# A change to a kernel

A Trainium2 kernel in Tile for eight cores. Each change is traced through the code before it is run; then its result is given, and at the end why.

## The inputs

From the reference program:

~~~python
kernel_name = 'mk_conv_seq_d1_conv_nhwc512_e2e14b'
_drawn_inputs = setup_float32
def setup_float32(seed: int = 0):
    np.random.seed(seed)
    _w = jnp.asarray
    def _rec_inputs():
        import jax
        import jax.numpy as jnp
        _gk = jax.random.key(0)
        x = 7.22e-05 + 1 * jax.random.normal(jax.random.fold_in(_gk, 1), (16, 32, 32, 512), jnp.float32)
        return x
    x = _rec_inputs()
    def _L0_conv_setup():
        import jax, jax.numpy as jnp
        import numpy as np
        GROUPS = 32
        EPS = 0.001
        def group_norm(x, gamma, beta):
            B, H, W, C = x.shape
            g = GROUPS
            xg = x.reshape(B, H, W, g, C // g)
            mean = jnp.mean(xg, axis=(1, 2, 4), keepdims=True)
            var = jnp.var(xg, axis=(1, 2, 4), keepdims=True)
            xn = (xg - mean) * jax.lax.rsqrt(var + EPS)
            xn = xn.reshape(B, H, W, C)
            return xn * gamma + beta
        key = jax.random.key(0)
        ks = jax.random.split(key, 8)
        B, H, W, C = (16, 32, 32, 512)
        s = C ** (-0.5)
        return {'x': jax.random.normal(ks[0], (B, H, W, C), jnp.float32), 'gamma': jnp.ones((C,), jnp.float32), 'beta': jnp.zeros((C,), jnp.float32), 'wq': jax.random.normal(ks[1], (C, C), jnp.float32) * s, 'bq': jnp.zeros((C,), jnp.float32), 'wk': jax.random.normal(ks[2], (C, C), jnp.float32) * s, 'bk': jnp.zeros((C,), jnp.float32), 'wv': jax.random.normal(ks[3], (C, C), jnp.float32) * s, 'bv': jnp.zeros((C,), jnp.float32), 'wp': jax.random.normal(ks[4], (C, C), jnp.float32) * s, 'bp': jnp.zeros((C,), jnp.float32), 'index': 0}
    _L0_conv_all = _L0_conv_setup()
    _L0_conv_in = {k: v for k, v in _L0_conv_all.items() if k in ('gamma', 'beta', 'wq', 'bq', 'wk', 'bk', 'wv', 'bv', 'wp', 'bp', )}
    del _L0_conv_all
    return {
        "x": x,
        "L0_conv_gamma": _L0_conv_in["gamma"],
        "L0_conv_beta": _L0_conv_in["beta"],
        "L0_conv_wq": _L0_conv_in["wq"],
        "L0_conv_bq": _L0_conv_in["bq"],
        "L0_conv_wk": _L0_conv_in["wk"],
        "L0_conv_bk": _L0_conv_in["bk"],
        "L0_conv_wv": _L0_conv_in["wv"],
        "L0_conv_bv": _L0_conv_in["bv"],
        "L0_conv_wp": _L0_conv_in["wp"],
        "L0_conv_bp": _L0_conv_in["bp"],
    }
def setup_float32(seed=0):
    import zlib
    import numpy as np
    out = dict(_drawn_inputs(seed))
    spreads = {'L0_conv_gamma': (1.0, 0.2),
     'L0_conv_beta': (0.0, 0.1),
     'L0_conv_bq': (0.0, 0.8),
     'L0_conv_bk': (0.0, 0.8),
     'L0_conv_bv': (0.0, 0.1),
     'L0_conv_bp': (0.0, 0.1)}
    factors = {}
    for name, (base, spread) in spreads.items():
        noise = np.random.default_rng([zlib.crc32(name.encode()), seed]).standard_normal(out[name].shape)
        drawn = base * np.exp(spread * noise) if base else spread * noise
        out[name] = jnp.asarray(drawn.astype(out[name].dtype))
    for name, factor in factors.items():
        out[name] = (out[name] * factor).astype(out[name].dtype)
    return out
def setup_inputs():
    return {k: jnp.asarray(v).astype(jnp.bfloat16) for k, v in setup_float32(0).items()}
~~~

## The kernel

This version passes the check below.

~~~python
import ml_dtypes
import numpy as np
import concourse.bass as bass
import concourse.tile as tile
from concourse import mybir
from concourse.libnrt import (
    PhysicalAddress,
    get_dma_mask_from_physical,
    logical_to_physical_core_id,
)
BF = mybir.dt.bfloat16
F32 = mybir.dt.float32
ACTF = mybir.ActivationFunctionType
OP = mybir.AluOpType
ENG = mybir.EngineType
N_CORES = 8
NB = 2
N = 1024
C = 512
KT = 4
NT = 8
EPS = 0.001
QB = 256
NQ = N // QB
HC = C // 2
PW = HC // 2 + 2
def input_shard_spec():
    row4 = (("core_a", "core_b"), None)
    return {
        "x": (("core_a", "core_b", "hbm"), None, None, None),
        "L0_conv_wq": row4,
        "L0_conv_wv": row4,
        "L0_conv_wk": ("hbm", None),
        "L0_conv_wp": (None, "hbm"),
        "L0_conv_bp": ("hbm",),
    }
def kernel(tc, ins, outs):
    nc = tc.nc
    x = ins["x"].rearrange("b h w c -> b (h w) c")
    out = outs[0].rearrange("b h w c -> b (h w) c")
    out_v = out.rearrange("(r b) (p j) c -> b p r j c", b=NB, j=NT)
    PE = nc.tensor
    V = nc.vector
    S = nc.scalar
    G = nc.gpsimd
    groups = [list(range(N_CORES))]
    scale = float(C) ** -0.5
    with (
        tc.tile_pool(name="const", bufs=1) as cp,
        tc.tile_pool(name="big", bufs=1) as bp,
        tc.tile_pool(name="recv", bufs=1) as rp,
        tc.tile_pool(name="work", bufs=2) as wk_,
        tc.tile_pool(name="small", bufs=2) as sp,
        tc.tile_pool(name="psA", bufs=3, space=bass.MemoryType.PSUM) as psA,
        tc.tile_pool(name="psT", bufs=2, space=bass.MemoryType.PSUM) as psT,
        tc.tile_pool(name="psO", bufs=2, space=bass.MemoryType.PSUM) as psO,
        tc.tile_pool(name="psS", bufs=1, space=bass.MemoryType.PSUM) as psS,
        tc.manual_schedule(engines={ENG.PE}),
    ):
        ident = cp.tile([128, 128], BF, name="ident")
        ident_f = cp.tile([128, 128], F32, name="ident_f")
        grpm = cp.tile([128, 128], F32, name="grpm")
        ident_d = nc.inline_tensor(np.eye(128).astype(ml_dtypes.bfloat16), name="ident_c")
        identf_d = nc.inline_tensor(np.eye(128, dtype=np.float32), name="identf_c")
        grp_d = nc.inline_tensor(
            np.kron(np.eye(8), np.full((16, 16), 1.0 / 16)).astype(np.float32), name="grp_c"
        )
        wq_sh = cp.tile([128, C], BF, name="wq_sh")
        wk_sh = cp.tile([128, 2, C], BF, name="wk_sh")
        wv_sh = cp.tile([128, C], BF, name="wv_sh")
        wp_sh = cp.tile([128, KT, HC], BF, name="wp_sh")
        x_sb = [bp.tile([128, NT, C], BF, name=f"x_sb{b}") for b in range(NB)]
        x_src = [x[b].rearrange("(p j) c -> p j c", j=NT) for b in range(NB)]
        nc.scalar.dma_start(ident[:], ident_d[:])
        nc.sync.dma_start(wk_sh[:], ins["L0_conv_wk"].rearrange("(i p) d -> p i d", p=128))
        nc.sync.dma_start(wq_sh[:], ins["L0_conv_wq"][:, :])
        for q in range(4):
            nc.sync.dma_start(x_sb[0][:, 2 * q : 2 * q + 2], x_src[0][:, 2 * q : 2 * q + 2])
        nc.sync.dma_start(wv_sh[:], ins["L0_conv_wv"][:, :])
        nc.sync.dma_start(wp_sh[:], ins["L0_conv_wp"].rearrange("(k p) d -> p k d", p=128))
        for q in range(2):
            nc.sync.dma_start(x_sb[1][:, 4 * q : 4 * q + 4], x_src[1][:, 4 * q : 4 * q + 4])
        vecs = {}
        for v, n in (("bq", KT), ("gamma", KT), ("beta", KT), ("bv", KT), ("bp", 2)):
            vecs[v] = cp.tile([128, n], BF, name=f"vec_{v}")
        nc.gpsimd.dma_start(vecs["bq"][:], ins["L0_conv_bq"].rearrange("(k p) -> p k", p=128))
        nc.gpsimd.dma_start(grpm[:], grp_d[:])
        for v in ("gamma", "beta", "bv", "bp"):
            nc.gpsimd.dma_start(vecs[v][:], ins[f"L0_conv_{v}"].rearrange("(k p) -> p k", p=128))
        nc.scalar.dma_start(ident_f[:], identf_d[:])
        ones_f = cp.tile([128, 1], F32, name="ones_f")
        V.memset(ones_f[:], 1.0)
        ones_b = cp.tile([128, 1], BF, name="ones_b")
        V.memset(ones_b[:], 1.0)
        negh = cp.tile([128, KT], F32, name="negh")
        V.memset(negh[:], -0.5)
        payA = cp.tile([128, PW], F32, name="payA")
        payM = cp.tile([128, PW], F32, name="payM")
        GA32 = cp.tile([128, N_CORES, PW], F32, name="GA")
        GM32 = cp.tile([128, N_CORES, PW], F32, name="GM")
        GA = GA32[:].rearrange("p r w -> p (r w)").bitcast(BF).rearrange("p (r w) -> p r w", r=N_CORES)
        GM = GM32[:].rearrange("p r w -> p (r w)").bitcast(BF).rearrange("p (r w) -> p r w", r=N_CORES)
        wqT = cp.tile([128, KT, 128], BF, name="wqT")
        wkT = cp.tile([128, KT, HC], BF, name="wkT")
        wvT = cp.tile([128, KT, 128], BF, name="wvT")
        def tr128(dst, src):
            pt = psA.tile([128, KT, 128], BF, name="pa")
            for k in range(KT):
                PE.transpose(pt[:, k], src[:, k * 128 : (k + 1) * 128], ident[:])
            S.copy(dst, pt[:])
        def product(pay, lT, r):
            pa = psA.tile([128, HC], F32, name="pa")
            for k in range(KT):
                PE.matmul(pa[:], lT[:, k], r[:, k], start=(k == 0), stop=(k == KT - 1))
            V.tensor_copy(pay[:, : HC // 2].bitcast(BF), pa[:])
        def vec_product(w, v):
            pu = psS.tile([128, 2], F32, name="pg")
            for i in range(2):
                for k in range(KT):
                    PE.matmul(
                        pu[:, i : i + 1], w[:, k, i * 128 : (i + 1) * 128],
                        v[:, k : k + 1], start=(k == 0), stop=(k == KT - 1),
                    )
            return pu
        for i in range(2):
            tr128(wkT[:, :, i * 128 : (i + 1) * 128], wk_sh[:, i])
        tr128(wqT[:], wq_sh[:])
        product(payA, wqT, wkT)
        pu = vec_product(wkT, vecs["bq"])
        V.tensor_copy(payA[:, HC // 2 :], pu[:])
        xT = [bp.tile([128, KT, N], BF, name=f"xT{b}") for b in range(NB)]
        xnT = [bp.tile([128, KT, N], BF, name=f"xnT{b}") for b in range(NB)]
        def transpose_x(b, q):
            pt = psT.tile([128, KT, 2, 128], BF, name="pt")
            for jj in range(2):
                for ct in range(KT):
                    PE.transpose(
                        pt[:, ct, jj], x_sb[b][:, 2 * q + jj, ct * 128 : (ct + 1) * 128], ident[:]
                    )
            S.copy(
                xT[b][:, :, q * 256 : (q + 1) * 256],
                pt[:].rearrange("p k j n -> p k (j n)"),
            )
        gram = psO.tile([128, KT, 128], F32, name="po")
        sums = psO.tile([128, KT], F32, name="po")
        for q in range(4):
            transpose_x(0, q)
            for j in (2 * q, 2 * q + 1):
                for ct in range(KT):
                    blk = x_sb[0][:, j, ct * 128 : (ct + 1) * 128]
                    PE.matmul(gram[:, ct], blk, blk, start=(j == 0 and ct == 0),
                              stop=(j == NT - 1), skip_group_check=True)
                    PE.matmul(sums[:, ct : ct + 1], blk, ones_b[:],
                              start=(j == 0 and ct == 0), stop=(j == NT - 1),
                              skip_group_check=True)
        me0 = sp.tile([128, 2, KT], F32, name="me")
        junk = sp.tile([128, 128], F32, name="junk", bufs=1)
        for ct in range(KT):
            V.scalar_tensor_tensor(
                junk[:], gram[:, ct], 1.0 / N, ident_f[:], OP.mult, OP.mult,
                accum_out=me0[:, 1, ct : ct + 1],
            )
        V.tensor_scalar(me0[:, 0], sums[:], 1.0 / N, None, OP.mult)
        gam_f = cp.tile([128, KT], F32, name="gam_f")
        bet_f = cp.tile([128, KT], F32, name="bet_f")
        def finish_norm(b, me):
            pg = psS.tile([128, 2, KT], F32, name="pg")
            PE.matmul(pg[:], grpm[:], me[:], start=True, stop=True)
            gm = sp.tile([128, 2, KT], F32, name="gm")
            V.tensor_copy(gm[:], pg[:])
            m2 = sp.tile([128, KT], F32, name="m2")
            V.tensor_tensor(m2[:], gm[:, 0], gm[:, 0], OP.mult)
            ve = sp.tile([128, KT], F32, name="ve")
            V.scalar_tensor_tensor(ve[:], gm[:, 1], EPS, m2[:], OP.add, OP.subtract)
            rs = sp.tile([128, KT], F32, name="rs")
            G.tensor_tensor(rs[:], ve[:], negh[:], OP.pow)
            sc = sp.tile([128, KT], F32, name="sc")
            V.tensor_tensor(sc[:], rs[:], gam_f[:], OP.mult)
            nb = sp.tile([128, KT], F32, name="nb")
            V.tensor_tensor(nb[:], gm[:, 0], sc[:], OP.mult)
            V.tensor_tensor(nb[:], bet_f[:], nb[:], OP.subtract)
            for ct in range(KT):
                V.tensor_scalar(
                    xnT[b][:, ct], xT[b][:, ct], sc[:, ct : ct + 1], nb[:, ct : ct + 1],
                    OP.mult, OP.add,
                )
        V.tensor_copy(gam_f[:], vecs["gamma"][:])
        V.tensor_copy(bet_f[:], vecs["beta"][:])
        finish_norm(0, me0)
        tr128(wvT[:], wv_sh[:])
        product(payM, wvT, wp_sh)
        pc = vec_product(wp_sh, vecs["bv"])
        bp_f = cp.tile([128, 2], F32, name="bp_f")
        V.tensor_copy(bp_f[:], vecs["bp"][:])
        V.tensor_tensor(payM[:, HC // 2 :], pc[:], bp_f[:], OP.add)
        with tc.collective(
            replica_groups=groups, shared_outs=[GA32[:], GM32[:]], sems=2,
            alternate_barrier_sems=True,
        ) as cc:
            incA = cc.remote_dma_broadcast_einops(
                GA32[:], payA[:], remote_sem=cc.sems[0], repeat="R p f -> S p R f"
            )
            incM = cc.remote_dma_broadcast_einops(
                GM32[:], payM[:], remote_sem=cc.sems[1], repeat="R p f -> S p R f"
            )
            cc.wait_inc(cc.sems[0], incA, acquire=[GA32[:]])
            cc.wait_inc(cc.sems[1], incM, acquire=[GM32[:]])
        for q in range(4):
            transpose_x(1, q)
        crow = cp.tile([128, C], F32, name="crow")
        def make_crow():
            cb = cp.tile([128, KT, 128], F32, name="cb")
            pcr = psA.tile([128, C], F32, name="pa")
            for ct in range(KT):
                src = GM32[:, ct // 2, HC // 2 + ct % 2 : HC // 2 + ct % 2 + 1]
                V.tensor_copy(cb[:, ct], src.broadcast_to([128, 128]))
            for ct in range(KT):
                PE.matmul(pcr[:, ct * 128 : (ct + 1) * 128], cb[:, ct], ident_f[:],
                          start=True, stop=True)
            V.tensor_copy(crow[:], pcr[:])
        def project_t(b):
            tT = wk_.tile([128, KT, N], BF, name="tT")
            for h in range(2):
                for ct in range(KT):
                    pa = psA.tile([128, 512], F32, name="pa")
                    for k in range(KT):
                        PE.matmul(
                            pa[:], GA[:, 2 * k + ct // 2, (ct % 2) * 128 : (ct % 2) * 128 + 128],
                            xnT[b][:, k, h * 512 : (h + 1) * 512],
                            start=(k == 0), stop=(k == KT - 1),
                        )
                    u = GA32[:, ct // 2, HC // 2 + ct % 2 : HC // 2 + ct % 2 + 1]
                    S.activation(
                        tT[:, ct, h * 512 : (h + 1) * 512], pa[:], ACTF.Identity, bias=u
                    )
            return tT
        def project_v(b):
            vv = wk_.tile([128, NT, C], BF, name="vv")
            for m in range(NT):
                pa = psA.tile([128, 512], F32, name="pa")
                for k in range(KT):
                    PE.matmul(
                        pa[:].rearrange("p (h c) -> p h c", h=2),
                        xnT[b][:, k, m * 128 : (m + 1) * 128],
                        GM[:, 2 * k : 2 * k + 2, :HC],
                        start=(k == 0), stop=(k == KT - 1),
                    )
                V.tensor_tensor(vv[:, m], pa[:], crow[:], OP.add)
            return vv
        l_all = cp.tile([128, NB * NT], F32, name="l_all")
        rl = cp.tile([128, NB * NT], F32, name="rl")
        def scores(b, q, tT):
            PT = wk_.tile([128, NT, QB], BF, name="PT", bufs=3)
            acc = wk_.tile([128, QB], F32, name="acc")
            for m in range(NT):
                pa = psA.tile([128, QB], F32, name="pa")
                for k in range(KT):
                    PE.matmul(
                        pa[:], xnT[b][:, k, m * 128 : (m + 1) * 128],
                        tT[:, k, q * QB : (q + 1) * QB],
                        start=(k == 0), stop=(k == KT - 1),
                    )
                S.activation(PT[:, m], pa[:], ACTF.Exp, scale=scale)
                if m == 1:
                    V.tensor_tensor(acc[:], PT[:, 0], PT[:, 1], OP.add)
                elif m > 1:
                    V.tensor_tensor(acc[:], acc[:], PT[:, m], OP.add)
            return PT, acc
        stages = {}
        def pv(b, q, i, PT, acc, vv, send, ch):
            j = q * 2 + i
            js, n = ch
            if i == 0:
                pl = psS.tile([128, 2], F32, name="pg")
                for ii in range(2):
                    PE.matmul(
                        pl[:, ii : ii + 1], acc[:, ii * 128 : (ii + 1) * 128], ones_f[:],
                        start=True, stop=True,
                    )
                V.tensor_copy(l_all[:, b * NT + j : b * NT + j + 2], pl[:])
                V.reciprocal(
                    rl[:, b * NT + j : b * NT + j + 2], l_all[:, b * NT + j : b * NT + j + 2]
                )
            if j == js:
                stages["t"] = wk_.tile([128, 2, C], BF, name="stage", bufs=3)
            stage = stages["t"]
            po = psO.tile([128, C], F32, name="po")
            for m in range(NT):
                PE.matmul(
                    po[:], PT[:, m, i * 128 : (i + 1) * 128], vv[:, m],
                    start=(m == 0), stop=(m == NT - 1),
                )
            V.scalar_tensor_tensor(
                stage[:, j - js], po[:], rl[:, b * NT + j : b * NT + j + 1], x_sb[b][:, j],
                OP.mult, OP.add,
            )
            if j == js + n - 1:
                send(js, n, stage)
        recv = [rp.tile([128, N_CORES - 1, 2, C], BF, name=f"recv{i}") for i in range(NT // 2)]
        def sender(cc, b, slot_of):
            def send(js, n, stage):
                ch = slot_of[js]
                dst = recv[js // 2]
                lo = js % 2
                for arm in tc.SwitchCoreId([ENG.Pool, ENG.SP], n=512):
                    rank = arm.logical % N_CORES
                    base = arm.logical - rank
                    root = PhysicalAddress.from_phys(
                        logical_to_physical_core_id(base, arm.node_id_4, trn_type="TRN2")
                    )
                    if rank == 0:
                        inc = 0
                        for r in range(1, N_CORES):
                            src = logical_to_physical_core_id(
                                base + r, arm.node_id_4, trn_type="TRN2"
                            )
                            inc += get_dma_mask_from_physical(src, root.phys).bit_count()
                        nc.sync.dma_start(out_v[b, :, 0, js : js + n], stage[:, :n])
                        cc.wait_entry_barrier(synchronizes=[])
                        cc.wait_inc(cc.sems[ch], inc, acquire=[dst[:, :, lo : lo + n]])
                        nc.sync.dma_start(out_v[b, :, 1:, js : js + n], dst[:, :, lo : lo + n])
                    else:
                        mask = get_dma_mask_from_physical(arm.pa.phys, root.phys)
                        cc.remote_dma(
                            dst[:, rank - 1, lo : lo + n], stage[:, :n], remote_sem=cc.sems[ch],
                            pid=root.pnc, routing_id=root.rid, dma_engine_mask=mask,
                        )
            return send
        def chunks(b):
            sizes = [2, 2, 2, 2] if b == 0 else [2, 2, 2, 1, 1]
            starts = np.cumsum([0] + sizes[:-1]).tolist()
            return {j: (s, n) for s, n in zip(starts, sizes) for j in range(s, s + n)}, {
                s: i for i, s in enumerate(starts)
            }
        tT = {0: project_t(0)}
        blocks = {}
        def sc(b, q):
            blocks[b, q] = scores(b, q, tT[b])
        sc(0, 0)
        make_crow()
        vv = {0: project_v(0)}
        me1 = sp.tile([128, 2, KT], F32, name="me")
        for ct in range(KT):
            st = sp.tile([128, 2, 6], F32, name="st")
            for h in range(2):
                V.bn_stats(st[:, h], xT[1][:, ct, h * 512 : (h + 1) * 512])
            mv = sp.tile([128, 2], F32, name="mv")
            V.bn_aggr(mv[:], st[:])
            V.tensor_copy(me1[:, 0, ct : ct + 1], mv[:, 0:1])
            V.scalar_tensor_tensor(
                me1[:, 1, ct : ct + 1], mv[:, 0:1], mv[:, 0:1], mv[:, 1:2], OP.mult, OP.add
            )
        for b in range(NB):
            ch_of, slot_of = chunks(b)
            with tc.collective(
                replica_groups=groups, shared_outs=[r[:] for r in recv], sems=len(slot_of),
                alternate_barrier_sems=True,
            ) as cc:
                send = sender(cc, b, slot_of)
                def out_tile(q, i):
                    PT, acc = blocks[b, q]
                    pv(b, q, i, PT, acc, vv[b], send, ch_of[2 * q + i])
                sc(b, 1)
                out_tile(0, 0)
                out_tile(0, 1)
                sc(b, 2)
                if b == 0:
                    finish_norm(1, me1)
                out_tile(1, 0)
                out_tile(1, 1)
                if b == 0:
                    sc(b, 3)
                    out_tile(2, 0)
                    out_tile(2, 1)
                    tT[1] = project_t(1)
                    out_tile(3, 0)
                    out_tile(3, 1)
                    sc(1, 0)
                    vv[1] = project_v(1)
                else:
                    out_tile(2, 0)
                    sc(b, 3)
                    out_tile(2, 1)
                    out_tile(3, 0)
                    out_tile(3, 1)
~~~

## The check

Each version is built for the chip and then run in the instruction-level simulator with its race detector on. The run must end, and the outputs must be finite and agree with the reference within bounds. A version can fail by a data race, a semaphore race, a deadlock, NaN or inf, wrong values, a read of memory that it has not written, or a refusal by the build. The simulator fills memory that was never written with NaN and refuses most reads of bytes that still belong to an earlier tile. Tile gives a tile its slot at its first write; tiles of one tag take their slots in the order in which the code first writes them, while other ready work may be reordered; a deadlock over slots is found when the kernel is built. The race detector takes semaphore waits and drains, with what follows from them, as order. Queue order serves between TensorE's matmuls and transposes, except in the row-tile case below; on another engine it does not order a compute instruction's write after an earlier compute instruction's read, whatever the distance. It also counts as data races, when nothing orders them, two engines on one PSUM bank and 32-partition quadrant, reads included; two matmuls from different row tiles of one tiling mode into one bank and quadrant; and two Pool instructions in which different Q7 cores both read or both write the same 16 partitions, the cores being counted from each operand's start partition. A wait on an engine's compute instruction covers its earlier compute instructions. Most reads of SBUF or PSUM bytes last written under another tensor's name are refused, padding included.

## Change 1, to the kernel above

~~~diff
--- before.py
+++ after.py
@@ -55,7 +55,7 @@
         tc.tile_pool(name="psT", bufs=2, space=bass.MemoryType.PSUM) as psT,
         tc.tile_pool(name="psO", bufs=2, space=bass.MemoryType.PSUM) as psO,
         tc.tile_pool(name="psS", bufs=1, space=bass.MemoryType.PSUM) as psS,
-        tc.manual_schedule(engines={ENG.PE}),
+        tc.manual_schedule(),
     ):
         ident = cp.tile([128, 128], BF, name="ident")
         ident_f = cp.tile([128, 128], F32, name="ident_f")
@@ -71,29 +71,34 @@
         wp_sh = cp.tile([128, KT, HC], BF, name="wp_sh")
         x_sb = [bp.tile([128, NT, C], BF, name=f"x_sb{b}") for b in range(NB)]
         x_src = [x[b].rearrange("(p j) c -> p j c", j=NT) for b in range(NB)]
+        warm = cp.tile([128, 512], BF, name="warm")
+        V.memset(warm[:], 0.0)
+        nc.sync.dma_start(wk_sh[:], ins["L0_conv_wk"].rearrange("(i p) d -> p i d", p=128))
         nc.scalar.dma_start(ident[:], ident_d[:])
-        nc.sync.dma_start(wk_sh[:], ins["L0_conv_wk"].rearrange("(i p) d -> p i d", p=128))
         nc.sync.dma_start(wq_sh[:], ins["L0_conv_wq"][:, :])
         for q in range(4):
             nc.sync.dma_start(x_sb[0][:, 2 * q : 2 * q + 2], x_src[0][:, 2 * q : 2 * q + 2])
-        nc.sync.dma_start(wv_sh[:], ins["L0_conv_wv"][:, :])
-        nc.sync.dma_start(wp_sh[:], ins["L0_conv_wp"].rearrange("(k p) d -> p k d", p=128))
-        for q in range(2):
-            nc.sync.dma_start(x_sb[1][:, 4 * q : 4 * q + 4], x_src[1][:, 4 * q : 4 * q + 4])
         vecs = {}
         for v, n in (("bq", KT), ("gamma", KT), ("beta", KT), ("bv", KT), ("bp", 2)):
             vecs[v] = cp.tile([128, n], BF, name=f"vec_{v}")
-        nc.gpsimd.dma_start(vecs["bq"][:], ins["L0_conv_bq"].rearrange("(k p) -> p k", p=128))
-        nc.gpsimd.dma_start(grpm[:], grp_d[:])
+        def load_vec(eng, v):
+            eng.dma_start(vecs[v][:], ins[f"L0_conv_{v}"].rearrange("(k p) -> p k", p=128))
+        load_vec(nc.gpsimd, "bq")
+        nc.sync.dma_start(wv_sh[:], ins["L0_conv_wv"][:, :])
+        nc.sync.dma_start(wp_sh[:], ins["L0_conv_wp"].rearrange("(k p) d -> p k d", p=128))
         for v in ("gamma", "beta", "bv", "bp"):
-            nc.gpsimd.dma_start(vecs[v][:], ins[f"L0_conv_{v}"].rearrange("(k p) -> p k", p=128))
-        nc.scalar.dma_start(ident_f[:], identf_d[:])
+            load_vec(nc.sync, v)
+        for q in range(2):
+            nc.sync.dma_start(x_sb[1][:, 4 * q : 4 * q + 4], x_src[1][:, 4 * q : 4 * q + 4])
         ones_f = cp.tile([128, 1], F32, name="ones_f")
         V.memset(ones_f[:], 1.0)
         ones_b = cp.tile([128, 1], BF, name="ones_b")
         V.memset(ones_b[:], 1.0)
         negh = cp.tile([128, KT], F32, name="negh")
         V.memset(negh[:], -0.5)
+        pw = psA.tile([128, 512], F32, name="pa")
+        for _ in range(7):
+            PE.matmul(pw[:], warm[:, :128], warm[:], start=True, stop=True)
         payA = cp.tile([128, PW], F32, name="payA")
         payM = cp.tile([128, PW], F32, name="payM")
         GA32 = cp.tile([128, N_CORES, PW], F32, name="GA")
@@ -112,7 +117,7 @@
             pa = psA.tile([128, HC], F32, name="pa")
             for k in range(KT):
                 PE.matmul(pa[:], lT[:, k], r[:, k], start=(k == 0), stop=(k == KT - 1))
-            V.tensor_copy(pay[:, : HC // 2].bitcast(BF), pa[:])
+            S.copy(pay[:, : HC // 2].bitcast(BF), pa[:])
         def vec_product(w, v):
             pu = psS.tile([128, 2], F32, name="pg")
             for i in range(2):
@@ -125,44 +130,29 @@
         for i in range(2):
             tr128(wkT[:, :, i * 128 : (i + 1) * 128], wk_sh[:, i])
         tr128(wqT[:], wq_sh[:])
+        nc.scalar.dma_start(ident_f[:], identf_d[:])
+        nc.scalar.dma_start(grpm[:], grp_d[:])
         product(payA, wqT, wkT)
         pu = vec_product(wkT, vecs["bq"])
         V.tensor_copy(payA[:, HC // 2 :], pu[:])
         xT = [bp.tile([128, KT, N], BF, name=f"xT{b}") for b in range(NB)]
         xnT = [bp.tile([128, KT, N], BF, name=f"xnT{b}") for b in range(NB)]
-        def transpose_x(b, q):
+        def transpose_x(b, q, eng):
             pt = psT.tile([128, KT, 2, 128], BF, name="pt")
             for jj in range(2):
                 for ct in range(KT):
                     PE.transpose(
                         pt[:, ct, jj], x_sb[b][:, 2 * q + jj, ct * 128 : (ct + 1) * 128], ident[:]
                     )
-            S.copy(
-                xT[b][:, :, q * 256 : (q + 1) * 256],
-                pt[:].rearrange("p k j n -> p k (j n)"),
-            )
-        gram = psO.tile([128, KT, 128], F32, name="po")
-        sums = psO.tile([128, KT], F32, name="po")
-        for q in range(4):
-            transpose_x(0, q)
-            for j in (2 * q, 2 * q + 1):
-                for ct in range(KT):
-                    blk = x_sb[0][:, j, ct * 128 : (ct + 1) * 128]
-                    PE.matmul(gram[:, ct], blk, blk, start=(j == 0 and ct == 0),
-                              stop=(j == NT - 1), skip_group_check=True)
-                    PE.matmul(sums[:, ct : ct + 1], blk, ones_b[:],
-                              start=(j == 0 and ct == 0), stop=(j == NT - 1),
-                              skip_group_check=True)
-        me0 = sp.tile([128, 2, KT], F32, name="me")
-        junk = sp.tile([128, 128], F32, name="junk", bufs=1)
-        for ct in range(KT):
-            V.scalar_tensor_tensor(
-                junk[:], gram[:, ct], 1.0 / N, ident_f[:], OP.mult, OP.mult,
-                accum_out=me0[:, 1, ct : ct + 1],
-            )
-        V.tensor_scalar(me0[:, 0], sums[:], 1.0 / N, None, OP.mult)
+            src = pt[:].rearrange("p k j n -> p k (j n)")
+            dst = xT[b][:, :, q * 256 : (q + 1) * 256]
+            if eng is S:
+                S.copy(dst, src)
+            else:
+                V.tensor_copy(dst, src)
         gam_f = cp.tile([128, KT], F32, name="gam_f")
         bet_f = cp.tile([128, KT], F32, name="bet_f")
+        bp_f = cp.tile([128, 2], F32, name="bp_f")
         def finish_norm(b, me):
             pg = psS.tile([128, 2, KT], F32, name="pg")
             PE.matmul(pg[:], grpm[:], me[:], start=True, stop=True)
@@ -172,27 +162,20 @@
             V.tensor_tensor(m2[:], gm[:, 0], gm[:, 0], OP.mult)
             ve = sp.tile([128, KT], F32, name="ve")
             V.scalar_tensor_tensor(ve[:], gm[:, 1], EPS, m2[:], OP.add, OP.subtract)
+            mg = sp.tile([128, KT], F32, name="mg")
+            V.tensor_tensor(mg[:], gm[:, 0], gam_f[:], OP.mult)
             rs = sp.tile([128, KT], F32, name="rs")
             G.tensor_tensor(rs[:], ve[:], negh[:], OP.pow)
+            nb = sp.tile([128, KT], F32, name="nb")
+            V.tensor_tensor(nb[:], mg[:], rs[:], OP.mult)
             sc = sp.tile([128, KT], F32, name="sc")
             V.tensor_tensor(sc[:], rs[:], gam_f[:], OP.mult)
-            nb = sp.tile([128, KT], F32, name="nb")
-            V.tensor_tensor(nb[:], gm[:, 0], sc[:], OP.mult)
             V.tensor_tensor(nb[:], bet_f[:], nb[:], OP.subtract)
             for ct in range(KT):
                 V.tensor_scalar(
                     xnT[b][:, ct], xT[b][:, ct], sc[:, ct : ct + 1], nb[:, ct : ct + 1],
                     OP.mult, OP.add,
                 )
-        V.tensor_copy(gam_f[:], vecs["gamma"][:])
-        V.tensor_copy(bet_f[:], vecs["beta"][:])
-        finish_norm(0, me0)
-        tr128(wvT[:], wv_sh[:])
-        product(payM, wvT, wp_sh)
-        pc = vec_product(wp_sh, vecs["bv"])
-        bp_f = cp.tile([128, 2], F32, name="bp_f")
-        V.tensor_copy(bp_f[:], vecs["bp"][:])
-        V.tensor_tensor(payM[:, HC // 2 :], pc[:], bp_f[:], OP.add)
         with tc.collective(
             replica_groups=groups, shared_outs=[GA32[:], GM32[:]], sems=2,
             alternate_barrier_sems=True,
@@ -200,13 +183,41 @@
             incA = cc.remote_dma_broadcast_einops(
                 GA32[:], payA[:], remote_sem=cc.sems[0], repeat="R p f -> S p R f"
             )
+            gram = psO.tile([128, KT, 128], F32, name="po")
+            sums = psO.tile([128, KT], F32, name="po")
+            for q in range(4):
+                transpose_x(0, q, S if q % 2 == 0 else V)
+                for j in (2 * q, 2 * q + 1):
+                    for ct in range(KT):
+                        blk = x_sb[0][:, j, ct * 128 : (ct + 1) * 128]
+                        PE.matmul(gram[:, ct], blk, blk, start=(j == 0 and ct == 0),
+                                  stop=(j == NT - 1), skip_group_check=True)
+                        PE.matmul(sums[:, ct : ct + 1], blk, ones_b[:],
+                                  start=(j == 0 and ct == 0), stop=(j == NT - 1),
+                                  skip_group_check=True)
+            me0 = sp.tile([128, 2, KT], F32, name="me")
+            junk = sp.tile([128, 128], F32, name="junk", bufs=2)
+            V.tensor_scalar(me0[:, 0], sums[:], 1.0 / N, None, OP.mult)
+            for ct in range(KT):
+                V.scalar_tensor_tensor(
+                    junk[:], gram[:, ct], 1.0 / N, ident_f[:], OP.mult, OP.mult,
+                    accum_out=me0[:, 1, ct : ct + 1],
+                )
+            tr128(wvT[:], wv_sh[:])
+            product(payM, wvT, wp_sh)
+            pc = vec_product(wp_sh, vecs["bv"])
+            V.tensor_copy(gam_f[:], vecs["gamma"][:])
+            V.tensor_copy(bet_f[:], vecs["beta"][:])
+            finish_norm(0, me0)
+            V.tensor_copy(bp_f[:], vecs["bp"][:])
+            V.tensor_tensor(payM[:, HC // 2 :], pc[:], bp_f[:], OP.add)
             incM = cc.remote_dma_broadcast_einops(
                 GM32[:], payM[:], remote_sem=cc.sems[1], repeat="R p f -> S p R f"
             )
             cc.wait_inc(cc.sems[0], incA, acquire=[GA32[:]])
             cc.wait_inc(cc.sems[1], incM, acquire=[GM32[:]])
         for q in range(4):
-            transpose_x(1, q)
+            transpose_x(1, q, S)
         crow = cp.tile([128, C], F32, name="crow")
         def make_crow():
             cb = cp.tile([128, KT, 128], F32, name="cb")
@@ -249,59 +260,66 @@
             return vv
         l_all = cp.tile([128, NB * NT], F32, name="l_all")
         rl = cp.tile([128, NB * NT], F32, name="rl")
-        def scores(b, q, tT):
-            PT = wk_.tile([128, NT, QB], BF, name="PT", bufs=3)
+        def scores(b, j0, n, tT):
+            w = n * 128
+            PT = wk_.tile([128, NT, QB], BF, name="PT")
             acc = wk_.tile([128, QB], F32, name="acc")
             for m in range(NT):
                 pa = psA.tile([128, QB], F32, name="pa")
                 for k in range(KT):
                     PE.matmul(
-                        pa[:], xnT[b][:, k, m * 128 : (m + 1) * 128],
-                        tT[:, k, q * QB : (q + 1) * QB],
+                        pa[:, :w], xnT[b][:, k, m * 128 : (m + 1) * 128],
+                        tT[:, k, j0 * 128 : j0 * 128 + w],
                         start=(k == 0), stop=(k == KT - 1),
                     )
-                S.activation(PT[:, m], pa[:], ACTF.Exp, scale=scale)
+                S.activation(PT[:, m, :w], pa[:, :w], ACTF.Exp, scale=scale)
                 if m == 1:
-                    V.tensor_tensor(acc[:], PT[:, 0], PT[:, 1], OP.add)
+                    V.tensor_tensor(acc[:, :w], PT[:, 0, :w], PT[:, 1, :w], OP.add)
                 elif m > 1:
-                    V.tensor_tensor(acc[:], acc[:], PT[:, m], OP.add)
+                    V.tensor_tensor(acc[:, :w], acc[:, :w], PT[:, m, :w], OP.add)
             return PT, acc
-        stages = {}
-        def pv(b, q, i, PT, acc, vv, send, ch):
-            j = q * 2 + i
-            js, n = ch
-            if i == 0:
-                pl = psS.tile([128, 2], F32, name="pg")
-                for ii in range(2):
-                    PE.matmul(
-                        pl[:, ii : ii + 1], acc[:, ii * 128 : (ii + 1) * 128], ones_f[:],
-                        start=True, stop=True,
-                    )
-                V.tensor_copy(l_all[:, b * NT + j : b * NT + j + 2], pl[:])
-                V.reciprocal(
-                    rl[:, b * NT + j : b * NT + j + 2], l_all[:, b * NT + j : b * NT + j + 2]
+        def row_sums(b, j0, n, acc):
+            pl = psS.tile([128, 2], F32, name="pg")
+            for ii in range(n):
+                PE.matmul(
+                    pl[:, ii : ii + 1], acc[:, ii * 128 : (ii + 1) * 128], ones_f[:],
+                    start=True, stop=True,
                 )
-            if j == js:
-                stages["t"] = wk_.tile([128, 2, C], BF, name="stage", bufs=3)
-            stage = stages["t"]
-            po = psO.tile([128, C], F32, name="po")
-            for m in range(NT):
-                PE.matmul(
-                    po[:], PT[:, m, i * 128 : (i + 1) * 128], vv[:, m],
-                    start=(m == 0), stop=(m == NT - 1),
-                )
-            V.scalar_tensor_tensor(
-                stage[:, j - js], po[:], rl[:, b * NT + j : b * NT + j + 1], x_sb[b][:, j],
-                OP.mult, OP.add,
-            )
-            if j == js + n - 1:
-                send(js, n, stage)
+            c0 = b * NT + j0
+            V.tensor_copy(l_all[:, c0 : c0 + n], pl[:, :n])
+            V.reciprocal(rl[:, c0 : c0 + n], l_all[:, c0 : c0 + n])
+        def block(b, j0, n, parts, send, extra=None):
+            PT, acc = scores(b, j0, n, tT[b])
+            stage = wk_.tile([128, 2, C], BF, name="stage", bufs=3)
+            for i in range(n):
+                j = j0 + i
+                cw = C // parts
+                for c0 in range(0, C, cw):
+                    po = psO.tile([128, C], F32, name="po")
+                    for m in range(NT):
+                        PE.matmul(
+                            po[:, :cw], PT[:, m, i * 128 : (i + 1) * 128], vv[b][:, m, c0 : c0 + cw],
+                            start=(m == 0), stop=(m == NT - 1),
+                        )
+                    if i == 0 and c0 == 0:
+                        row_sums(b, j0, n, acc)
+                    V.scalar_tensor_tensor(
+                        stage[:, i, c0 : c0 + cw], po[:, :cw], rl[:, b * NT + j : b * NT + j + 1],
+                        x_sb[b][:, j, c0 : c0 + cw], OP.mult, OP.add,
+                    )
+                    if parts > 1:
+                        send(j0, n, c0, c0 + cw, stage)
+            if extra is not None:
+                extra()
+            if parts == 1:
+                send(j0, n, 0, C, stage)
         recv = [rp.tile([128, N_CORES - 1, 2, C], BF, name=f"recv{i}") for i in range(NT // 2)]
-        def sender(cc, b, slot_of):
-            def send(js, n, stage):
-                ch = slot_of[js]
+        def sender(cc, b):
+            slot = iter(range(len(cc.sems)))
+            def send(js, n, c0, c1, stage):
+                sem = cc.sems[next(slot)]
+                lo = js % 2
                 dst = recv[js // 2]
-                lo = js % 2
                 for arm in tc.SwitchCoreId([ENG.Pool, ENG.SP], n=512):
                     rank = arm.logical % N_CORES
                     base = arm.logical - rank
@@ -315,32 +333,29 @@
                                 base + r, arm.node_id_4, trn_type="TRN2"
                             )
                             inc += get_dma_mask_from_physical(src, root.phys).bit_count()
-                        nc.sync.dma_start(out_v[b, :, 0, js : js + n], stage[:, :n])
+                        nc.sync.dma_start(out_v[b, :, 0, js : js + n, c0:c1], stage[:, :n, c0:c1])
                         cc.wait_entry_barrier(synchronizes=[])
-                        cc.wait_inc(cc.sems[ch], inc, acquire=[dst[:, :, lo : lo + n]])
-                        nc.sync.dma_start(out_v[b, :, 1:, js : js + n], dst[:, :, lo : lo + n])
+                        got = dst[:, :, lo : lo + n, c0:c1]
+                        cc.wait_inc(sem, inc, acquire=[got])
+                        if n == 1:
+                            got, to = dst[:, :, lo, c0:c1], out_v[b, :, 1:, js, c0:c1]
+                        else:
+                            to = out_v[b, :, 1:, js : js + n]
+                        nc.sync.dma_start(to, got)
                     else:
                         mask = get_dma_mask_from_physical(arm.pa.phys, root.phys)
                         cc.remote_dma(
-                            dst[:, rank - 1, lo : lo + n], stage[:, :n], remote_sem=cc.sems[ch],
-                            pid=root.pnc, routing_id=root.rid, dma_engine_mask=mask,
+                            dst[:, rank - 1, lo : lo + n, c0:c1], stage[:, :n, c0:c1],
+                            remote_sem=sem, pid=root.pnc, routing_id=root.rid,
+                            dma_engine_mask=mask,
                         )
             return send
-        def chunks(b):
-            sizes = [2, 2, 2, 2] if b == 0 else [2, 2, 2, 1, 1]
-            starts = np.cumsum([0] + sizes[:-1]).tolist()
-            return {j: (s, n) for s, n in zip(starts, sizes) for j in range(s, s + n)}, {
-                s: i for i, s in enumerate(starts)
-            }
-        tT = {0: project_t(0)}
-        blocks = {}
-        def sc(b, q):
-            blocks[b, q] = scores(b, q, tT[b])
-        sc(0, 0)
+        tT, vv = {}, {}
+        tT[0] = project_t(0)
         make_crow()
-        vv = {0: project_v(0)}
+        vv[0] = project_v(0)
         me1 = sp.tile([128, 2, KT], F32, name="me")
-        for ct in range(KT):
+        def stats1(ct):
             st = sp.tile([128, 2, 6], F32, name="st")
             for h in range(2):
                 V.bn_stats(st[:, h], xT[1][:, ct, h * 512 : (h + 1) * 512])
@@ -350,36 +365,29 @@
             V.scalar_tensor_tensor(
                 me1[:, 1, ct : ct + 1], mv[:, 0:1], mv[:, 0:1], mv[:, 1:2], OP.mult, OP.add
             )
-        for b in range(NB):
-            ch_of, slot_of = chunks(b)
-            with tc.collective(
-                replica_groups=groups, shared_outs=[r[:] for r in recv], sems=len(slot_of),
-                alternate_barrier_sems=True,
-            ) as cc:
-                send = sender(cc, b, slot_of)
-                def out_tile(q, i):
-                    PT, acc = blocks[b, q]
-                    pv(b, q, i, PT, acc, vv[b], send, ch_of[2 * q + i])
-                sc(b, 1)
-                out_tile(0, 0)
-                out_tile(0, 1)
-                sc(b, 2)
-                if b == 0:
+        def extra0(q):
+            def go():
+                if q < 2:
+                    stats1(2 * q)
+                    stats1(2 * q + 1)
+                elif q == 2:
                     finish_norm(1, me1)
-                out_tile(1, 0)
-                out_tile(1, 1)
-                if b == 0:
-                    sc(b, 3)
-                    out_tile(2, 0)
-                    out_tile(2, 1)
-                    tT[1] = project_t(1)
-                    out_tile(3, 0)
-                    out_tile(3, 1)
-                    sc(1, 0)
-                    vv[1] = project_v(1)
-                else:
-                    out_tile(2, 0)
-                    sc(b, 3)
-                    out_tile(2, 1)
-                    out_tile(3, 0)
-                    out_tile(3, 1)
+            return go
+        with tc.collective(
+            replica_groups=groups, shared_outs=[r[:] for r in recv], sems=4,
+            alternate_barrier_sems=True,
+        ) as cc:
+            send = sender(cc, 0)
+            for q in range(4):
+                block(0, 2 * q, 2, 1, send, extra0(q))
+        tT[1] = project_t(1)
+        vv[1] = project_v(1)
+        with tc.collective(
+            replica_groups=groups, shared_outs=[r[:] for r in recv], sems=6,
+            alternate_barrier_sems=True,
+        ) as cc:
+            send = sender(cc, 1)
+            for q in range(3):
+                block(1, 2 * q, 2, 1, send)
+            block(1, 6, 1, 1, send)
+            block(1, 7, 1, 2, send)
~~~

### Trace

1. The diff, hunk by hunk:
 - `tc.manual_schedule(engines={ENG.PE})` becomes `tc.manual_schedule()`, so the argument naming only PE is gone.
 - New `warm` [128,512] BF, memset; load order and load queues change; seven `PE.matmul(pw[:], ...)` into a psA "pa" tile.
 - `product` copies with `S.copy`; the `ident_f` and `grpm` loads move to the scalar queue.
 - `transpose_x` takes an engine, S or V.
 - `finish_norm` gains `mg` and computes `nb` in another order.
 - The statistics of batch 0, the payM work and `finish_norm(0, me0)` move inside the first collective, between `incA` and `incM`; `junk` has bufs=2.
 - `scores` takes `j0, n`; PT drops from 3 bufs to 2; `row_sums` and `block` replace `pv`.
 - `sender` uses an iterator over semaphores and column ranges `c0:c1`; sems are 4, then 6.

2. Warm-up. `V.memset(warm[:], 0.0)` writes all 512 columns before PE reads `warm[:, :128]` and `warm[:]`. The output has 512 fp32 columns, one bank, and each matmul has start=True. `pw` is never read and takes one of three psA slots until its last matmul. Tile adds the wait of PE on V. Closed.

3. Loads. Each vector still has one writer: bq on gpsimd, and gamma, beta, bv and bp on sync. `ident_f` and `grpm` are first read in the statistics and in `finish_norm`, after their issue in program order. `S.copy(pay[:, : HC // 2].bitcast(BF), pa[:])` writes 256 bf16 over 128 fp32 columns in SBUF, which ScalarE may do from PSUM. Columns 128..129 are written by V. payA is therefore complete before its broadcast.

4. Semaphore count. Batch 0: four blocks with parts=1 give four sends for sems=4. Batch 1: three sends at j=0,2,4, one at j=6, and two from `block(1, 7, 1, 2, send)` (c0=0, 256), which is 6 for sems=6. The iterator advances once per `send` call, outside the arms, so all ranks agree on the slot. Last trip: js=7, lo=1, dst=recv[3], columns 0:256 and then 256:512, disjoint from js=6 with lo=0. No two increments meet one wait.

5. Narrow blocks. For n=1, w=128, and `PT[:, m, :w]`, `acc[:, :w]` and `pa[:, :w]` are both written and read within 128 columns. `row_sums` with n=1 reads `pl[:, :1]`. Nothing unwritten is read.

6. Slots of PT, stage and psO under in-order issue. Block q writes PT, reads it through its own PV matmuls and ends before block q+1 writes. Stage (3 slots) is first reused at the fourth block, after the first send. `gram` and `sums` hold both "po" slots until V has read them, and the next po is in `block`, later on every queue. These raise no cycle.

7. Tag "pg" in psS, bufs=1. PSUM has 8 banks: psA 3 + psT 2 + psO 2 + psS 1 = 8, which is the whole memory. `pu[:]` in `vec_product`, `pg` in `finish_norm` and `pl` in `row_sums` all carry `name="pg"`, so they share the one slot; separate slots would not fit. Question: does each user read its tile out before the next user writes?
 - `pu = vec_product(wkT, vecs["bq"])` is followed at once by `V.tensor_copy(payA[:, HC // 2 :], pu[:])`. Closed.
 - `pc = vec_product(wp_sh, vecs["bv"])` takes the slot with eight PE matmuls. Its only reader is `V.tensor_tensor(payM[:, HC // 2 :], pc[:], bp_f[:], OP.add)`.
 - In the old code that reader came with no "pg" tile in between, since `finish_norm(0, me0)` stood before `pc`. Now the text reads: `pc = ...`, gamma copy, beta copy, `finish_norm(0, me0)`, bp copy, then the reader of `pc`.

8. The order by hand. PE queue: the matmuls of `pc`, then `PE.matmul(pg[:], grpm[:], me[:], start=True, stop=True)`. The second needs the slot of `pc`, whose release depends on all accessors of `pc`, the payM add included. V queue: gam_f copy, bet_f copy, `V.tensor_copy(gm[:], pg[:])`, m2, ve, mg, nb, sc, nb, four `V.tensor_scalar` into xnT, bp_f copy, and only then the payM add. `V.tensor_copy(gm[:], pg[:])` needs the PE matmul into `pg`. So the matmul waits for the add, the add stands behind the gm copy, and the gm copy waits for the matmul.

9. Can V issue the payM add earlier? Its inputs, `pc` and `bp_f`, do not depend on `finish_norm`, so a scheduler free to reorder V could pull it and the bp_f copy forward. In the old kernel only PE was held to written order. The call now names no engine; its plain reading is that every engine is scheduled manually, V included, and the rest of the diff (S/V alternation, `mg` placed before the Pool `pow`) is written for a hand-kept order. Under that order the cycle has no exit. No other slot of "pg" exists, and no other engine reads `pc`.

10. Remaining places. In `finish_norm`, `nb` is written from `mg` and `rs`, then from `bet_f` and itself, on one engine with Tile's waits. `rs` comes from the Pool `pow` on SBUF operands, as GPSIMD cannot reach PSUM by the Trainium skill's PSUM page. `V.tensor_copy(dst, src)` in `transpose_x` reads bf16 PSUM into SBUF, which that page permits. `stats1` fills all four columns of me1 in q=0 and q=1 before `finish_norm(1, me1)` at q=2.

11. Weighing. The semaphore slots, narrow blocks, loads and PT slots close. The single "pg" slot forms a wait cycle between PE and V at `finish_norm(0, me0)`, certain when V keeps program order, and found when the kernel is built. The only doubt is whether the argument-free `manual_schedule()` holds V to written order. The forecast is a deadlock over the psS slot.

Verdict before the run: it deadlocks (chance of passing: 6 in 100).

### Result

The version deadlocked.

~~~text
concourse.bass_interp.DeadlockException: Deadlock detected!
Tile pg_360 (needed by I-361, InstMatmult from kernel.py::158) is waiting for a slot of tag 'pg' (without tag= or offset=, a tile's tag is its name) of pool 'psS' (bufs=1); all of that tag's slots are held by pg_349.
If the tiles on a line above must be live at the same time, raise bufs= for their tag or give some of them another tag.
Core 0, ins I-363, InstTensorCopy from kernel.py::160 deadlocked waiting for instruction I-361, InstMatmult from kernel.py::158 to complete in instruction I-363
Core 0, ins I-365, InstTensorTensor from kernel.py::162 deadlocked waiting for instruction I-363, InstTensorCopy from kernel.py::160 to complete in instruction I-365
Core 0, ins I-367, InstTensorScalarPtr from kernel.py::164 deadlocked waiting for instruction I-363, InstTensorCopy from kernel.py::160 to complete in instruction I-367
Core 0, ins I-367, InstTensorScalarPtr from kernel.py::164 deadlocked waiting for instruction I-365, InstTensorTensor from kernel.py::162 to complete in instruction I-367
Core 0, ins I-369, InstTensorTensor from kernel.py::166 deadlocked waiting for instruction I-363, InstTensorCopy from kernel.py::160 to complete in instruction I-369
Core 0, ins I-369, InstTensorTensor from kernel.py::166 deadlocked waiting for instruction I-367, InstTensorScalarPtr from kernel.py::164 to start in instruction I-369
Core 0, ins I-371, InstTensorTensor from kernel.py::168 deadlocked waiting for instruction I-367, InstTensorScalarPtr from kernel.py::164 to complete in instruction I-371
Core 0, ins I-373, InstTensorTensor from kernel.py::170 deadlocked waiting for instruction I-369, InstTensorTensor from kernel.py::166 to complete in instruction I-373
Core 0, ins I-373, InstTensorTensor from kernel.py::170 deadlocked waiting for instruction I-371, InstTensorTensor from kernel.py::168 to complete in instruction I-373
Core 0, ins I-375, InstTensorTensor from kernels/tile_own_7d94633
~~~

## Trying a fix

Steps 7 and 8 found it. `pg_349` is the `pc` tile, I-361 the grouping matmul at line 158, and I-363 the `gm` copy behind it. A repair must put `pc`'s only reader before `finish_norm(0, me0)`; this keeps one slot. The message is cut at I-375.

~~~diff
--- before.py
+++ after.py
@@ -209,7 +209,7 @@
             V.tensor_copy(gam_f[:], vecs["gamma"][:])
             V.tensor_copy(bet_f[:], vecs["beta"][:])
-            finish_norm(0, me0)
             V.tensor_copy(bp_f[:], vecs["bp"][:])
             V.tensor_tensor(payM[:, HC // 2 :], pc[:], bp_f[:], OP.add)
+            finish_norm(0, me0)
             incM = cc.remote_dma_broadcast_einops(
                 GM32[:], payM[:], remote_sem=cc.sems[1], repeat="R p f -> S p R f"
~~~

The add now needs only the `pc` matmuls and the bias load, neither of which waits for `finish_norm`, so it can free the slot for the group matmul. `pu` and each `pl` are already read before the next `pg` tile. PSUM stays at eight banks and no tile is added. The remaining risk is a fault in the new collectives or column-sliced sends that the build deadlock hid; their counts of 4 and 6 agree with the code. Chance of passing: 87 in 100.

The patched version passed the check.

The pass confirms that the cycle is gone and that the deadlock hid no second fault for the check; the patched version was not run on a chip. The patch cures the fault. PE had the `pc` matmuls ahead of the grouping matmul before the patch too, so the patch only moves the bias copy and the add ahead of the `finish_norm` work on V. "A repair must put `pc`'s only reader before `finish_norm(0, me0)`" is too strong: moving `pc = vec_product(wp_sh, vecs["bv"])` below that call would also part the two tiles.

## Why change 1 failed

A tile of a one-slot tag must be read out before the next tile of that tag is first written, in the order that the engines keep. The rule follows from the message, which asks for more slots or another tag when tiles must be live at the same time. Before the change, `finish_norm(0, me0)` ran ahead of `vec_product(wp_sh, vecs["bv"])`, so no `pg` tile came between `pc` and its reader.

On a chip. The build stops while the instructions are being ordered, so no program exists and nothing reaches a chip.

The trace in hindsight. The forecast was right, and by the real cause. Steps 7 and 8 decided it.

Step 6 goes too far in one phrase: "ends before block q+1 writes". For PT it holds: PE keeps block q's PV and row-sum matmuls ahead of the score matmuls whose results block q+1's `Exp` reads. It does not hold for the whole block, since the last `stage` write and the send of block q need not be over by then. Its conclusion does not rest on this. Step 1 is false where it says that the `ident_f` load moves to the scalar queue: it was there before and only moves later, while `grpm` does change from gpsimd to scalar. Step 4's "No two increments meet one wait" holds only for sends: on rank 0 each wait counts the increments of seven peers. Neither touches the verdict.

Step 9 rested on a reading of the argument-free `manual_schedule()`; the message's line in which I-369 waits for I-367 to start supports it, since the `mg` product reads nothing that the `ve` instruction writes. The pass of the patched version leaves no fault for the check in the places that steps 2 to 6 and 10 closed, which it shares.

To carry over. When a change moves a block that allocates a tile of a one-slot tag, or fixes the order of more engines, check that no other tile of that tag is first written between an earlier tile's write and its last read in that order.
